# A change to a kernel

A Trainium2 kernel in raw Bass. Each change is traced through the code before it is run; then its result is given, and at the end why.

## The inputs

From the reference program:

~~~python
kernel_name = 'mk_early_fusion_embed_d4_tok_img768_r4_b00562'
~~~

The reference program's inputs, by name, type and shape:

~~~text
x: float32 [16, 3, 84, 84]
x_txt: int32 [16, 77]
L0_tok_conv_w: float32 [192, 3, 16, 16]
L0_tok_conv_b: float32 [192]
L0_tok_pos_table: float32 [1024, 192]
L0_txt_token_embeddings: float32 [50257, 192]
L0_attn_position_embeds: float32 [511, 192]
L0_attn_Wq: float32 [4, 48, 192]
L0_attn_Wk: float32 [4, 48, 192]
L0_attn_bk: float32 [768]
L0_attn_Wv: float32 [4, 48, 48]
L0_attn_bv: float32 [192]
L0_attn_r_kernel: float32 [192, 12, 64]
L0_attn_r_w_bias: float32 [12, 64]
L0_attn_r_r_bias: float32 [12, 64]
L0_attn_Wo: float32 [192, 192]
L0_attn_bo: float32 [192]
L0_attn_gamma: float32 [192]
L0_attn_beta: float32 [192]
L0_ffn_slots: float32 [64, 192]
L0_ffn_scale: float32 [64]
L0_ffn_fc1_weight: float32 [64, 192, 768]
L0_ffn_fc1_bias: float32 [64, 768]
L0_ffn_fc2_weight: float32 [64, 768, 192]
L0_ffn_fc2_bias: float32 [64, 192]
L0_ffn_norm_weight: float32 [192]
L1_attn_ln1_g: float32 [192]
L1_attn_ln1_b: float32 [192]
L1_attn_in_proj_w: float32 [192, 768]
L1_attn_conv_w: float32 [384, 4]
L1_attn_conv_b: float32 [384]
L1_attn_out_proj_w: float32 [384, 192]
L1_attn_ln2_g: float32 [192]
L1_attn_ln2_b: float32 [192]
L1_attn_qkv_w: float32 [192, 576]
L1_attn_qkv_b: float32 [576]
L1_attn_attn_proj_w: float32 [192, 192]
L1_attn_attn_proj_b: float32 [192]
L1_attn_ln3_g: float32 [192]
L1_attn_ln3_b: float32 [192]
L1_attn_ffn1_w: float32 [192, 768]
L1_attn_ffn1_b: float32 [768]
L1_attn_ffn2_w: float32 [768, 192]
L1_attn_ffn2_b: float32 [192]
L1_ffn_router_w: float32 [8, 192]
L1_ffn_w1: float32 [8, 512, 192]
L1_ffn_w2: float32 [8, 192, 512]
L2_attn_w_q: float32 [192, 768]
L2_attn_w_k: float32 [192, 768]
L2_attn_w_v: float32 [192, 768]
L2_attn_w_o: float32 [768, 192]
L2_attn_b_o: float32 [192]
L2_ffn_in_weight: float32 [768, 192]
L2_ffn_in_bias: float32 [768]
L2_ffn_out_weight: float32 [768, 192]
L3_attn_W_qkv: float32 [192, 576]
L3_attn_b_qkv: float32 [576]
L3_ffn_router_w: float32 [8, 192]
L3_ffn_w1: float32 [8, 192, 768]
L3_ffn_b1: float32 [8, 768]
L3_ffn_w2: float32 [8, 768, 192]
L3_ffn_b2: float32 [8, 192]
~~~

## The kernel

This version passes the check below. Parts that the changes do not touch are left out, as marked.

~~~python
from contextlib import ExitStack, contextmanager
import numpy as np
import concourse.bass as bass
from concourse import mybir
F32 = mybir.dt.float32
I32 = mybir.dt.int32
ACT = mybir.ActivationFunctionType
ALU = mybir.AluOpType
AX = mybir.AxisListType
NB = 16
T = 102
NPATCH = 25
D = 192
KD = 96
GB = 4
NG = NB // GB
TG = GB * T
HEADS = 12
HPU = 3
# ... lines 20 to 23 left out
NSLOT = 64
NE = 8
# ... lines 26 to 32 left out
VOCAB = 50257
KP = 768
EPS = 1e-5
YTC = 2 * (NSLOT * NB + NB)
TILE = 128
PICKS = 2 * NB
TILES = (2 * NB * T + NE * (TILE - 1)) // TILE
XRING, WRING, YRING, HRING = 7, 5, 4, 2
# ... lines 41 to 60 left out
    def one(self, name, by=1):
        self.turn[name] = self.turn.get(name, 0) + by
        return by
    def take(self, name, by=1):
# ... lines 65 to 88 left out
def build(nc, t, out, scratch, flat, notes):
    rows_in = nc.dram_tensor("rows_in", (T * NB, 2 * TILE), F32, kind="Internal").ap()
    rows_out = nc.dram_tensor("rows_out", (2 * T * NB + TILES * TILE, D), F32, kind="Internal").ap()
    ctx = ExitStack()
    with ctx:
        def sb(name, shape, dt=F32):
            return ctx.enter_context(nc.sbuf_tensor(name, shape, dt))
        sem = {}
        def signal(*names):
            for name in names:
                sem[name] = ctx.enter_context(nc.semaphore(name))
        KZ = sb("KZ", [128, 2, 6, TG])
        KT, HT = KZ[:, 0, :, :], KZ[:, 1, :, :]
        KALL = KZ[:].rearrange("p a k t -> p (a k) t")
        V = sb("V", [T, GB * HEADS * 64])
# ... lines 104 to 106 left out
        H = sb("H", [T, NB, D])
# ... lines 108 to 113 left out
        ON = [sb(f"ON{j}", [T, FF]) for j in range(2)]
# ... lines 115 to 138 left out
        XG, XTG = ([flat_kt[:, 2 * TILE * j:2 * TILE * (j + 1)] for j in js]
                   for js in (range(XRING), range(XRING, XRING + 2)))
        YO = [flat_ht[:, HRING * FF + j * D:HRING * FF + (j + 1) * D] for j in range(YRING)]
        HG = [flat_ht[:, j * FF:(j + 1) * FF] for j in range(HRING)]
        ONEHOT = [buf[0:T, 0:NB * TILE].rearrange("p (b s) -> p b s", b=NB) for buf in (V, flat_ht)]
        WORTH = AREA[0:T, 0:PICKS * 2 * TILES].rearrange("p (j n) -> p j n", j=PICKS)
        REACHED = AREA[0:T, PICKS * 2 * TILES:PICKS * (3 * TILES + 1)].rearrange("p (j n) -> p j n", j=PICKS)
        HIGH = flat_kt[0:T, 0:PICKS * TILES].rearrange("p (j n) -> p j n", j=PICKS)
        XS = [V[:].rearrange("p (b d) -> p b d", b=NB), SLOTS[0:T, 0:NB * D].rearrange("p (b d) -> p b d", b=NB)]
# ... lines 148 to 154 left out
        SL, SL2 = ON[0][0:NSLOT, D:2 * D], ON[1][0:NSLOT, D:2 * D]
# ... lines 156 to 159 left out
        expo = sb("expo", [128, 2, GB])
# ... lines 161 to 169 left out
        IDS = sb("IDS", [T - NPATCH, NB], I32)
# ... lines 171 to 174 left out
        ORDER = sb("ORDER", [T, NE])
        WT8 = AREA[0:NE, 2 * NB * T:3 * NB * T].rearrange("p (b t) -> p b t", b=NB)
        spare = [QT[:, j, NB * NE:TG] for j in range(6)]
        CUM = sb("CUM", [T, 3, 4 + NE])
# ... lines 179 to 181 left out
        PAST = spare[1][0:T, 0:TILES * NE].rearrange("p (n e) -> p n e", e=NE)
        EXPERT = spare[2][0:T, 0:TILES]
        CHOICE, EMPTY = spare[3][:, 0:TILES], spare[3][:, TILES:2 * TILES]
        TOKEN, TARGET = sb("TOKEN", [128, TILES], I32), sb("TARGET", [128, TILES], I32)
        EXPERTS = sb("EXPERTS", [1, TILES], I32)
        GATE = sb("GATE", [128, TILES])
        NAMES = sb("NAMES", [T, PICKS])
        SPILL = sb("SPILL", [128, TILES])
# ... lines 190 to 212 left out
        patchT = HT[:, :, 0:NB * NPATCH].rearrange("p k (b n) -> p k b n", b=NB)
        convT = KT[:, :, 0:D]
        posE = ON[0][0:NPATCH, 2 * D:4 * D].rearrange("p (a d) -> p a d", a=2)
        slS = sb("slS", [NSLOT, 1])
        early = sb("early", [128, 2 * NSLOT + D])
        slT = early[0:KD, 0:2 * NSLOT].rearrange("p (k s) -> p k s", k=2)
        nw0 = early[0:T, 2 * NSLOT:]
        BEFORE, WITHIN = early[0:T, 0:T], early[0:T, 2 * NSLOT:2 * NSLOT + TILE]
        STEPS34 = early[0:T, 2 * NSLOT + TILE:2 * NSLOT + TILE + TILES + 1]
        fb2 = sb("fb2", [KD, 2, NSLOT])
        a1 = area()
        XALL = a1(KD, 2, NB * T)
        win1, wout1 = a1(KD, 2, 2 * INNER), a1(128, CT3, D)
        cw1, cb1 = a1(128, CT3, KCONV), a1(128, CT3)
        g1 = a1(KD, 3, 2)
        b1 = a1(KD, 3, 2)
        wqkv1, wqk1 = a1(KD, 2, 3 * D), a1(KD, 2, 2 * 384)
        bqk1, bv1 = a1(128, 6), a1(T, D)
        wp1, bp1 = a1(128, 3, D), a1(T, D)
        wf1, bf1, wf2, bf2 = a1(KD, 2, FF), a1(128, FT), a1(128, FT, D), a1(T, D)
        rt1 = sb("rt1", [KD, 2, NE])
        a2 = area()
        a2(KD, 2, NB * T)
        wq2, wk2, wv2 = a2(KD, 2, FF), a2(KD, 2, FF), a2(KD, 2, FF)
        wo2, bo2 = a2(128, 6, D), a2(T, D)
        wi2, bi2, wu2 = a2(KD, 2, FF), a2(128, FT), a2(128, FT, D)
        wqkv3, bqk3, bv3 = a2(KD, 2, 3 * D), a2(KD, 4), a2(T, D)
        decay = a2(T, T)
        rt3, bb1, bb2 = a2(KD, 2, NE), a2(128, NE, FT), a2(NE, D)
        psum = [ctx.enter_context(nc.psum_tensor(f"bank{k}", [128, 512], F32)) for k in range(8)]
        for k in range(8):
            signal(f"bank_full{k}", f"bank_free{k}")
        for r in range(WRING):
            signal(f"expert_in{r}", f"expert_used{r}")
        for r in range(XRING):
            signal(f"gathered{r}")
        for r in range(YRING):
# ... lines 250 to 256 stand in the diff
               "xn_ready", "xn_taken",
               "xt_ready",
               "xt_copied",
               "scores_ready",
               "probs_in", "probs_ready",
               "sums_ready",
               "exp_ready",
               "pr_ready", "pr_stored", "pos_loaded0", "pos_loaded1", "pos_used",
               "conv_ready", "gate_ready", "gated",
               "slot_in", "yt_ready", "yt_padded",
               "fc1_loaded0", "fc1_loaded1", "fc2_loaded0", "fc2_loaded1",
               "fc1_used0", "fc1_used1", "fc2_used0", "fc2_used1",
               "rows_ready", "rows_stored", "mask_ready", "experts_known", "places_ready", "gates_ready",
               "onehot_ready", "tokens_known", "targets_known", "tables_ready", "second_loaded",
               "y_ready", "y_loaded", "moe_done", "halves_cleared", "values_ready", "values_taken", "scaled",
               "attn0_done", "attn1_done",
               "router_ready", "out_ready", "out_stored")
        block = ctx.enter_context(nc.Block())
        def head(buf, h, per_tile, dk, cols):
            unit, j = h // HPU, h % HPU
            p = (unit % per_tile) * (128 // per_tile)
            return buf[p:p + dk, (unit // per_tile) * HPU + j, cols]
        def cols(bb):
            return slice(bb * T, (bb + 1) * T)
# ... lines 281 to 283 left out
        SCORES, VALUES = (SBANKS + XBANKS[:1], SBANKS), (OBANKS[:1] + XBANKS[1:], OBANKS[:1])
        def av_place(dv, h):
            if dv == 16:
                return 32 * (h % 4), 32, h // 4, 0
            return 64 * (h % 2), 64, h // 2 % 3, h // 6
        def av_filled(dv, unit):
            return unit % (UPB if dv == 16 else UPB // 2) == (UPB if dv == 16 else UPB // 2) - 1
        def by_head(dv):
            width = 32 if dv == 16 else dv
            return V[:, 0:GB * HEADS * width].rearrange("p (h d) -> p h d", d=width)
        def fills(dv):
            return 1 if dv == 16 else 2
        def fill_of(dv, n):
            return n // (UPB // fills(dv))
        def proj_step(bb, i):
            return min(UPB * bb + UPB + 6 + i, STEPS - 1)
        @block.sync
        def _(sp):
            at = Count("sp", notes)
            def load(dst, src, name):
                sp.dma_start(dst, src).then_inc(sem[name], at.one(name, 16))
            sp.sem_inc(sem["pr_stored"], at.one("pr_stored", 64))
            at.one("pos_used")
            load(patchT, t["patchT"], "patches_loaded")
# ... lines 308 to 313 stand in the diff
                for w, name in ((wq0, "Wq"), (wk0, "Wk")):
                    tiles = w[rows, g // 2, :].rearrange("p (j two d) -> p j two d", j=HPU, two=2)
                    load(tiles[:, :, g % 2, :], t[name][g].rearrange("i (j d) -> i j d", j=HPU), "w0_loaded")
                load(wv0[rows, g // 2, (g % 2) * 48:(g % 2) * 48 + 48], t["Wv"][g], "w0_loaded")
            load(rker, t["r_kernel"].rearrange("(k p) n -> p k n", p=KD), "w0_loaded")
            load(posT, t["posT"].rearrange("(k p) n -> p k n", p=KD), "w0_loaded")
            load(wo0, t["Wo"], "w0_loaded")
# ... lines 321 to 328 stand in the diff
                    sp.wait_ge(sem[f"fc1_used{half}"], q // 2)
                sp.dma_start(S1[half][0:KD], t["fc1"][four, 0:KD].rearrange("s p k f -> p s k f")
                             ).then_inc(sem[f"fc1_loaded{half}"], 16)
                sp.dma_start(S1[half][KD:KD + 1, :, 0, :], t["fc1"][four, KD:KD + 1, 0].rearrange("s p f -> p s f")
                             ).then_inc(sem[f"fc1_loaded{half}"], 16)
                if q < 2:
                    sp.dma_start(S2[half], t["fc2"][four].rearrange("s p f d -> p s f d")
                                 ).then_inc(sem[f"fc2_loaded{half}"], 16)
            fill_quad(0)
            with at.loop(sp, NG) as g:
                for bb in range(GB):
                    here = scratch[bass.ds(g * GB + bb, 1)].rearrange("o t n -> (o t) n")
                    sp.wait_ge(sem["pr_ready"], at.take("pr_ready"))
                    for r0, r1 in ROW_PARTS:
                        sp.dma_start(here[r0:r1], PR[bb % 2][r0:r1].rearrange("p h n -> p (h n)")
                                     ).then_inc(sem["pr_stored"], at.one("pr_stored", 16))
                    sp.wait_ge(sem["pr_stored"], at.now("pr_stored"))
                    if bb < 2:
                        sp.wait_ge(sem["pos_used"], at.now("pos_used"))
                    else:
                        sp.wait_ge(sem["pos_used"], at.take("pos_used"))
                    row = HEADS * NREL
                    for r0, r1 in ROW_PARTS:
                        shifted = bass.AP(tensor=flat.tensor,
# ... lines 353 to 357 left out
            def load_area(pieces, name):
                for dst, src, p in pieces:
                    load(dst, t[src].rearrange("(k p) n -> p k n", p=p) if p else t[src], name)
# ... lines 361 to 365 left out
            sp.wait_ge(sem["area_cleared"], 1)
            load_area(((win1, "in_proj", KD), (wout1, "out_proj", 128), (wqkv1, "qkv1", KD), (wp1, "proj1", 0),
                       (wf1, "ffn1", KD), (wf2, "ffn2", 128), (cw1, "conv1_w", 0), (cb1, "conv1_b", 0),
                       (g1, "ln_g", 0), (b1, "ln_b", 0), (bv1, "v1_b", 0), (bp1, "proj1_b", 0),
                       (bf1, "ffn1_b", 0), (bf2, "ffn2_b", 0)), "w1_loaded")
            for q in range(2):
                for u in range(UPB):
                    load(bqk1[32 * u:32 * u + 16, 3 * q:3 * q + 3], t["qk1_b"][q, u], "w1_loaded")
# ... lines 374 to 377 left out
            def store_rows(layer):
                for g in range(NG):
                    sp.wait_ge(sem["rows_ready"], at.take("rows_ready"))
                    for c0, c1, to in ((0, D, 0), (TILE, D, D)):
# ... lines 382 to 386 left out
            def load_experts(w1, n):
                sp.wait_ge(sem["experts_known"], at.take("experts_known"))
                for i in range(TILES):
# ... lines 390 to 393 left out
                    rows = w1[bass.ds(e, 1)].rearrange("o p k f -> (o p k) f")
# ... lines 395 to 399 left out
                for r in range(WRING):
                    if r != (TILES - 1) % WRING:
                        at.one(f"expert_used{r}")
            def load_outputs():
                for r in range(YRING):
                    sp.wait_ge(sem[f"scattered{r}"], at.take(f"scattered{r}", 16 * len(range(r, TILES, YRING))))
# ... lines 406 to 410 left out
            load_area(((wq2, "q2", KD), (wk2, "k2", KD), (wv2, "v2", KD), (wo2, "o2", 128),
                       (wi2, "in2", KD), (wu2, "up2", 128), (wqkv3, "qkv3", KD), (rt3, "router3", KD),
                       (bo2, "o2_b", 0), (bi2, "in2_b", 0), (bqk3, "qk3_b", 0), (bv3, "v3_b", 0),
                       (decay, "decay", 0), (bb1, "m3b1", 0), (bb2, "m3b2", 0)), "w2_loaded")
# ... lines 415 to 417 left out
            sp.wait_ge(sem["moe_done"], 1)
            sp.dma_start(second_weights(FT), t["m3w2"].rearrange("e p f d -> p e (f d)")
                         ).then_inc(sem["second_loaded"], 16)
            store_rows(1)
            load_experts(t["m3w1"], FF)
            load_outputs()
            with at.loop(sp, NG) as g:
                sp.wait_ge(sem["out_ready"], at.take("out_ready"))
                for p0, p1 in ROW_PARTS:
                    sp.dma_start(out[p0:p1, bass.ds(g * GB, GB), :], H[p0:p1, bass.ds(g * GB, GB), :]
                                 ).then_inc(sem["out_stored"], at.one("out_stored", 16))
            sp.wait_ge(sem["out_stored"], 2 * 16 * NG)
        @block.gpsimd
        def _(pool):
            at = Count("pool", notes)
            def step(ins):
                ins.then_inc(sem["pool_step"], at.one("pool_step"))
                pool.wait_ge(sem["pool_step"], at.now("pool_step"))
            pool.dma_start(IDS[:], t["ids"]).then_inc(sem["ids_loaded"], 16)
            for w in (wq0, wk0, wv0):
                pool.memset(w, 0.0).then_inc(sem["w0_cleared"], 1)
            step(pool.memset(ident[:], 0.0))
            step(pool.affine_select(out=ident[:], in_=ident[:], compare_op=ALU.not_equal, fill=1.0, base=0,
# ... lines 441 to 463 stand in the diff
                                   ALU.pow).then_inc(sem["power_out"], at.one("power_out"))
            power(1, NSLOT, 1)
            def powers(n):
                for _ in range(n):
                    power(0)
            def probabilities():
                for n in range(UNITS):
                    pool.wait_ge(sem["sums_ready"], at.take("sums_ready"))
                    p = PB[n % 4][:, 0:HPU, :]
                    scale = RCU[:, n % 4, 0:HPU].unsqueeze(2).to_broadcast([T, HPU, T])
                    pool.tensor_tensor(p, p, scale, ALU.mult).then_inc(sem["probs_ready"], 1)
            def dispatch_powers():
                power(0)
                power(1)
            powers(1)
            pool.wait_ge(sem["power_out"], at.now("power_out"))
            for half in range(2):
# ... lines 481 to 486 stand in the diff
                powers(1)
            dispatch_powers()
            probabilities()
            powers(1)
            pool.wait_ge(sem["attn0_done"], 1)
            pool.memset(YTB[0:KD, :, NSLOT * NB:], 0.0).then_inc(sem["yt_padded"], 1)
            pool.memset(YTB[KD:KD + 1, 0, :], 1.0).then_inc(sem["yt_padded"], 1)
            pool.wait_ge(sem["yt_padded"], 2)
            with at.loop(pool, NG - 1):
                dispatch_powers()
            pool.wait_ge(sem["fc1_used1"], QUADS // 2)
            pool.wait_ge(sem["fc2_used1"], QUADS // 2)
            step(pool.iota(STEPS34, pattern=[[1, TILES + 1]], base=0, channel_multiplier=0,
                           allow_small_or_imprecise_dtypes=True))
            step(pool.iota(WITHIN, pattern=[[1, TILE]], base=0, channel_multiplier=0,
                           allow_small_or_imprecise_dtypes=True))
            step(pool.tensor_scalar(WITHIN, WITHIN, 1.0 / TILE, -1.0, ALU.mult, ALU.add))
            pool.affine_select(out=BEFORE, in_=ones[0:T, 0:T], compare_op=ALU.is_ge, fill=0.0, base=-1,
                               pattern=[[1, T]], channel_multiplier=-1).then_inc(sem["tables_ready"], 1)
            pool.memset(bqk1, 0.0).then_inc(sem["area_cleared"], 1)
            pool.wait_ge(sem["area_cleared"], 1)
            step(pool.memset(wqk1, 0.0))
            pool.wait_ge(sem["w1_loaded"], 16 * W1_LOADS)
            for k in range(2):
                for q in range(2):
                    dst = wqk1[:, k, q * 384:(q + 1) * 384].rearrange("p (j u d) -> p u j d", j=HPU, d=32)
                    src = wqkv1[:, k, q * D:(q + 1) * D].rearrange("p (u j d) -> p u j d", j=HPU, d=16)
                    last = pool.tensor_copy(dst[:, :, :, 0:16], src)
            last.then_inc(sem["padded"], 1)
# ... lines 516 to 539 left out
            def expert_rows(loads):
                pool.wait_ge(sem["places_ready"], at.take("places_ready"))
                pool.tensor_tensor(WORTH[:, :, TILES:2 * TILES], HIGH, GATES.unsqueeze(2).to_broadcast([T, PICKS, TILES]),
                                   ALU.mult).then_inc(sem["gates_ready"], 1)
                def gather(i):
                    pool.indirect_dma_start(XG[i % XRING], None, rows_in,
                                            bass.IndirectOffsetOnAxis(ap=TOKEN[:, i:i + 1], axis=0),
                                            bounds_check=NB * T - 1, oob_is_err=False
# ... lines 548 to 553 left out
                for i in range(TILES):
                    pool.wait_ge(sem["y_ready"], at.take("y_ready"))
                    pool.indirect_dma_start(rows_out, bass.IndirectOffsetOnAxis(ap=TARGET[:, i:i + 1], axis=0),
                                            YO[i % YRING], None,
                                            bounds_check=2 * NB * T + TILES * TILE - 1, oob_is_err=False
                                            ).then_inc(sem[f"scattered{i % YRING}"], 16)
                    if i + XRING < TILES:
# ... lines 561 to 565 left out
            for r in range(YRING):
                pool.wait_ge(sem[f"scattered{r}"], 16 * len(range(r, TILES, YRING)))
# ... lines 568 to 577 left out
        def _(dve):
# ... lines 579 to 581 left out
            def step(ins):
                ins.then_inc(sem["vector_step"], at.one("vector_step"))
                dve.wait_ge(sem["vector_step"], at.now("vector_step"))
            def give(ins, name):
                ins.then_inc(sem[name], at.one(name))
            def full(k):
                dve.wait_ge(sem[f"bank_full{k}"], at.take(f"bank_full{k}"))
                return psum[k]
# ... lines 590 to 609 left out
            def layernorm(src, dst, eps=EPS, name=None, stats=None):
# ... lines 611 to 614 left out
                for bb in range(GB):
                    last = ts(dst(bb), src(bb), MV[:, bb, 0:1], RS[:, bb:bb + 1], ALU.subtract, ALU.mult)
# ... lines 617 to 623 left out
            def group(buf, g):
                return buf[:, bass.ds(g * GB, GB), :]
# ... lines 626 to 634 left out
            def a_of(g):
                return lambda bb: XA[:, bass.ds(g * GB + bb, 1), :].rearrange("p o d -> p (o d)")
            def h_of(g):
                return lambda bb: H[:, bass.ds(g * GB + bb, 1), :].rearrange("p o d -> p (o d)")
# ... lines 639 to 684 left out
                        last = dve.tensor_copy(v5[:, first:first + per, 0:dv], src)
                    else:
                        for j in range(per // HEADS):
                            last = tt(v5[:, first + j * HEADS:first + (j + 1) * HEADS, 0:dv],
                                      src[:, j * HEADS:(j + 1) * HEADS, :],
                                      bias.rearrange("p (h d) -> p h d", d=dv), ALU.add)
                    free(last, k)
            def pairs(consume):
                for first in range(0, GB, 2):
                    k = at.bank(OBANKS)
                    o = full(k)
                    last = None
                    for bb in (first, first + 1):
                        last = consume(bb, o[0:T, (bb - first) * D:(bb - first + 1) * D])
                    free(last, k)
            for k in SBANKS + OBANKS:
                dve.sem_inc(sem[f"bank_free{k}"], at.one(f"bank_free{k}"))
            dve.sem_inc(sem["pos_used"], at.one("pos_used"))
            def unit_slots():
                dve.wait_ge(sem["slots_loaded"], 16 * 5)
                step(dve.tensor_tensor_reduce(out=SL2, in0=SL, in1=SL, scale=1.0, scalar=0.0,
                                              op0=ALU.mult, op1=ALU.add, accum_out=SM[0:NSLOT, 0:1]))
                power(ts(VE[0:NSLOT, 0:1], SM[0:NSLOT, 0:1], 1.0, None, ALU.mult))
# ... lines 708 to 724 stand in the diff
                if isinstance(g, int) and g == 0:
                    dve.wait_ge(sem["xn_taken"], at.now("xn_ready"))
                else:
                    dve.wait_ge(sem["yt_ready"], at.now("yt_ready"))
                    at.one("yt_ready")
                x, ts_inv = XND[par], TS[par]
                for bb in range(GB):
                    last = ts(X1[:, bb, :], h_of(g)(bb), MV[:, bb, 0:1], RS[:, bb:bb + 1], ALU.subtract, ALU.mult)
                step(last)
                give(tt(x[:], X1[:], spread(nw0[:]), ALU.mult), "xn_ready")
                dve.wait_ge(sem["xn_ready"], at.now("xn_ready"))
                for bb in range(GB):
                    last = dve.tensor_tensor_reduce(out=X1[:, bb, :], in0=x[:, bb, :], in1=x[:, bb, :],
                                                    scale=1.0, scalar=0.0, op0=ALU.mult, op1=ALU.add,
                                                    accum_out=SM[:, bb:bb + 1])
                step(last)
                power(ts(VE[:], SM[:], 1.0, None, ALU.mult))
                step(ts(ts_inv[:], RS[:], EPS, None, ALU.max))
                step(dve.reciprocal(ts_inv[:], ts_inv[:]))
            dve.wait_ge(sem["w0_loaded"], W0_LOADS)
# ... lines 745 to 750 stand in the diff
                values(V, 16, bv0)
                attention(16, True, lambda bb, o, k: free(tt(a_of(g)(bb), o, a_of(g)(bb), ALU.add), k))
                layernorm(a_of(g), a_of(g), eps=1e-9)
# ... lines 754 to 761 stand in the diff
            def dispatch(par):
                k = at.bank(OBANKS)
                o = full(k)[0:T, 0:GB * NSLOT].rearrange("p (b s) -> p b s", b=GB)
                free(tt(LG4, o, wide(TS[par][:], NSLOT), ALU.mult), k)
                give(dve.tensor_reduce(MX[:], LG4, AX.X, ALU.max), "slot_in")
                dve.wait_ge(sem["slot_in"], at.now("slot_in"))
                give(tt(CW, LG4, wide(MX[:], NSLOT), ALU.subtract), "probs_in")
                dve.wait_ge(sem["probs_in"], at.now("probs_in"))
                k = at.bank(SBANKS)
                dve.wait_ge(sem["scores_ready"], at.take("scores_ready"))
                o = psum[k][0:NSLOT, 0:TG].rearrange("p (b t) -> p b t", b=GB)
                step(dve.tensor_reduce(MX[0:NSLOT, :], o, AX.X, ALU.max))
                give(tt(DP, o, wide(MX[0:NSLOT, :], T), ALU.subtract), "probs_in")
                dve.wait_ge(sem["exp_ready"], at.take("exp_ready"))
                step(dve.tensor_reduce(SM[:], CW, AX.X, ALU.add))
                step(dve.reciprocal(RC[:], SM[:]))
                give(tt(CW, CW, wide(RC[:], NSLOT), ALU.mult), "slot_in")
                dve.wait_ge(sem["exp_ready"], at.take("exp_ready"))
                step(dve.tensor_reduce(SM[0:NSLOT, :], DP, AX.X, ALU.add))
                step(dve.reciprocal(RC[0:NSLOT, :], SM[0:NSLOT, :]))
                give(tt(DP, DP, wide(RC[0:NSLOT, :], T), ALU.mult), "slot_in")
            with at.loop(dve, NG // 2 - 1) as i:
                for par in range(2):
# ... lines 785 to 797 left out
            def output_columns(q):
                k = at.bank(OBANKS)
                o = full(k)[0:KD, 0:2 * 128].rearrange("p (m s b) -> p m s b", m=2, s=RING)
                for m in range(2):
                    s = slice(q * RING, q * RING + RING)
                    last = tt(Y2T[:, m, s, :], o[:, m, :, 0:NB], wide(fb2[:, m, s], NB), ALU.add)
# ... lines 804 to 811 left out
            for first in range(0, NB, 2):
                k = at.bank(OBANKS)
                o = full(k)[0:T, 0:2 * D].rearrange("p (b d) -> p b d", b=2)
                free(tt(H[:, first:first + 2, :], H[:, first:first + 2, :], o, ALU.add), k)
            dve.wait_ge(sem["padded"], 1)
# ... lines 817 to 843 left out
            def attend_1(g):
                values(V, 16, bv1)
# ... lines 846 to 849 left out
            def mlp_1(g):
                pairs(lambda bb, o: tt(a_of(g)(bb), a_of(g)(bb), o, ALU.add))
                step(tt(group(H, g), group(H, g), group(XA, g), ALU.add))
# ... lines 853 to 875 left out
            def logits(g):
                k = at.bank(OBANKS)
                o = full(k)[0:T, 0:GB * NE].rearrange("p (b e) -> p b e", b=GB)
                free(dve.tensor_copy(LG[:, bass.ds(g * GB, GB), :], o), k)
# ... lines 880 to 886 left out
            def best_two():
                dve.wait_ge(sem["tables_ready"], 1)
                order = ORDER[:].unsqueeze(1).to_broadcast([T, NB, NE])
# ... lines 890 to 905 left out
            def places(layer):
# ... lines 907 to 913 left out
                step(ts(SHARES, o[:, NB * NE:NB * NE + NE], 1.0 / TILE, None, ALU.mult))
                step(tt(MORE, wide(SHARES, 13), STEPS34[:, 0:13].unsqueeze(1).to_broadcast([T, NE, 13]), ALU.is_gt))
                step(dve.tensor_reduce(CUM[:, 0, 4:], MORE, AX.X, ALU.add))
                step(tt(CUM[:, 1, 4:], CUM[:, 0, 4:], CUM[:, 0, 3:3 + NE], ALU.add))
                step(tt(CUM[:, 2, 4:], CUM[:, 1, 4:], CUM[:, 1, 2:2 + NE], ALU.add))
                step(tt(FULL8, CUM[:, 2, 4:], CUM[:, 2, 0:NE], ALU.add))
                step(tt(PAST, wide(STEPS34[:, 0:TILES], NE), FULL8.unsqueeze(1).to_broadcast([T, TILES, NE]),
                        ALU.is_ge))
                step(dve.tensor_reduce(EXPERT, PAST, AX.X, ALU.add))
                give(ts(EXPERTS[:], EXPERT[0:1], float(NE - 1), None, ALU.min), "experts_known")
                step(tt(FULL8, FULL8, CUM[:, 0, 4:], ALU.subtract))
                ranks = o[:, 0:NB * NE].rearrange("p (b e) -> p b e", b=NB)
                free(stt(E1[3], ranks, 1.0 / TILE, FULL8.unsqueeze(1).to_broadcast([T, NB, NE]), ALU.mult, ALU.add), k)
# ... lines 927 to 929 left out
                steps = STEPS34.unsqueeze(1).to_broadcast([T, PICKS, TILES + 1])
                step(tt(REACHED, wide(PLACE, TILES + 1), steps, ALU.is_ge))
                give(tt(HIGH, REACHED[:, :, 0:TILES], REACHED[:, :, 1:TILES + 1],
                        ALU.subtract), "places_ready")
                dve.wait_ge(sem["places_ready"], at.now("places_ready"))
                step(tt(WORTH[:, :, 0:TILES], HIGH, wide(NAMES[:], TILES), ALU.mult))
# ... lines 936 to 938 left out
                for c in range(2):
                    for half in range(2):
                        b = slice(half * (NB // 2), (half + 1) * (NB // 2))
                        give(tt(ONEHOT[c][:, b, :], wide(by_pick(PLACE, c)[:, b], TILE),
                                WITHIN.unsqueeze(1).to_broadcast([T, NB // 2, TILE]), ALU.is_equal), "onehot_ready")
                k = at.bank(OBANKS)
                o = full(k)
                named = o[:, 0:TILES]
                step(ts(CHOICE, named, float(NB * T + 1), float(-NB * T), ALU.is_ge, ALU.mult))
                step(tt(CHOICE, CHOICE, named, ALU.add))
                give(ts(TOKEN[:], CHOICE, -1.0, 0.0, ALU.add, ALU.max), "tokens_known")
                step(stt(EMPTY, named, 0.0, SPILL[:], ALU.is_equal, ALU.mult))
                give(stt(TARGET[:], named, -1.0, EMPTY, ALU.add, ALU.add), "targets_known")
                free(dve.tensor_copy(GATE[:], o[:, TILES:2 * TILES]), k)
            def experts():
                def turned_rows(i):
                    k = at.bank(SBANKS)
                    free(dve.tensor_copy(XTG[i % 2], full(k)[:, 0:2 * TILE]), k)
# ... lines 957 to 963 left out
                for i in range(TILES + 2):
                    if i < TILES:
# ... lines 966 to 970 left out
            def add_outputs(g):
                for c in range(2):
                    step(tt(group(H, g), group(H, g), group(YB[c], g), ALU.add))
# ... lines 974 to 993 left out
            dve.wait_ge(sem["w2_loaded"], 16 * W2_LOADS)
            def prepare_a2(g):
                add_outputs(g)
                layernorm(h_of(g), xn, name="xn_ready")
                step(tt(group(H, g), group(H, g), spread(bo2), ALU.add))
            def attend_2(g):
                values(V, 64, None)
# ... lines 1001 to 1003 left out
            def attend_3(g):
                for first in range(0, GB, 2):
                    k = at.bank(OBANKS)
                    o = full(k)
                    for bb in (first, first + 1):
                        last = tt(V[:, bb * D:(bb + 1) * D], o[0:T, (bb - first) * D:(bb - first + 1) * D],
# ... lines 1010 to 1013 left out
                free(stt(PT[0][:], o, float(np.float32(1) / np.sqrt(np.float32(D))),
# ... lines 1015 to 1027 left out
            for first in range(0, NB, 2):
                k = at.bank(OBANKS)
                o = full(k)[0:T, 0:2 * D].rearrange("p (b d) -> p b d", b=2)
                free(tt(H[:, first:first + 2, :], H[:, first:first + 2, :], o, ALU.add), k)
# ... lines 1032 to 1037 left out
        def _(act):
# ... lines 1039 to 1042 left out
            def full(k):
                act.wait_ge(sem[f"bank_full{k}"], at.take(f"bank_full{k}"))
                return psum[k]
# ... lines 1046 to 1050 left out
            def turned(dst, scale=None, bias=None):
                for part in range(2):
                    k = at.bank(XBANKS)
                    src = full(k)[0:KD, 0:TG]
                    if scale is None:
                        free(activation(dst[:, part, :], src, ACT.Copy), k)
                    else:
                        free(activation(dst[:, part, :], src, ACT.Identity, scale=scale[:, part:part + 1],
# ... lines 1059 to 1064 left out
            def expert_hidden(n, func, bias=None):
                if bias is not None:
                    act.wait_ge(sem["experts_known"], at.now("experts_known") + 2)
                for i in range(TILES):
                    if bias is not None:
                        e = act.value_load(EXPERTS[0:1, i:i + 1], min_val=0, max_val=NE - 1)
                    for j in range(2):
                        k = at.bank(FBANKS)
                        src = full(k)
                        dst = HG[i % HRING][:, j * (n // 2):(j + 1) * (n // 2)]
                        if bias is None:
                            free(activation(dst, src[:, 0:n // 2], func), k)
                            continue
                        for m in range(n // 2 // 128):
                            c = slice(m * 128, (m + 1) * 128)
                            last = activation(dst[:, c], src[:, c], func,
# ... lines 1081 to 1104 left out
            act.wait_ge(sem["constants_ready"], 1)
# ... lines 1106 to 1108 left out
            act.wait_ge(sem["w0_loaded"], W0_LOADS)
# ... lines 1110 to 1137 left out
            with at.loop(act, NG // 2) as i:
                for g in (2 * i, 2 * i + 1):
# ... lines 1140 to 1144 left out
                    free(activation(CT[:, bass.ds(g * GB, GB), :], src, ACT.Copy), k)
# ... lines 1146 to 1150 left out
                    activation(YT[:, 0, :, bass.ds(g * GB, GB)], src[:, 0], ACT.Copy)
                    free(activation(YT[:, 1, :, bass.ds(g * GB, GB)], src[:, 1], ACT.Copy), k)
# ... lines 1153 to 1165 left out
            act.wait_ge(sem["w1_loaded"], 16 * W1_LOADS)
            act.wait_ge(sem["padded"], 1)
# ... lines 1168 to 1176 left out
            with at.loop(act, NG) as g:
                turned(XT, g1[:, 1, :], b1[:, 1, :])
                for dst in range(3):
                    k = at.bank(XBANKS)
                    free(activation(QT[:, dst, :], full(k)[:, 0:TG], ACT.Identity, scale=-0.25,
                                    bias=bqk1[:, dst:dst + 1]), k)
# ... lines 1183 to 1201 left out
            act.wait_ge(sem["w2_loaded"], 16 * W2_LOADS)
# ... lines 1203 to 1216 left out
            with at.loop(act, NG) as g:
                turned(XT)
                for dst in range(4):
                    k = at.bank(XBANKS)
                    free(activation((QT, KT)[dst // 2][0:KD, dst % 2, :], full(k)[0:KD, 0:TG], ACT.Identity,
                                    bias=bqk3[:, dst:dst + 1]), k)
# ... lines 1223 to 1228 left out
            expert_hidden(FF, ACT.Gelu, lambda e, m: bb1[:, bass.ds(e, 1), m])
        @block.tensor
        def _(pe):
# ... lines 1232 to 1242 left out
            def product(dst, pieces):
                for n, (lhsT, rhs) in enumerate(pieces):
                    last = pe.matmul(dst, lhsT, rhs, start=n == 0, stop=n == len(pieces) - 1)
                    if n == 0 and len(pieces) > 1:
                        say_taken(last)
                return last
# ... lines 1249 to 1273 left out
            def pairs(pieces):
                out = []
                for first in range(0, GB, 2):
                    k, p = claim(OBANKS)
                    for bb in (first, first + 1):
                        last = product(p[0:T, (bb - first) * D:(bb - first + 1) * D], pieces(bb))
                    out.append(filled(last, k))
                return out
            def mlp(tiles, w1, x, w2):
                tokens = []
                for m in range(tiles):
                    k, p = claim(FBANKS)
                    last = product(p[:, 0:TG], [(w1[:, part, m * 128:(m + 1) * 128], x(part)) for part in range(2)])
# ... lines 1287 to 1296 left out
            def attention(per_tile, dv, wo, v_moved, pos=None):
# ... lines 1298 to 1333 left out
                        k = places[f % len(places)]
                        if n == 0:
                            moved(*v_moved)
                        moved(pt_moved[n])
                        if f >= len(places) and (unit == 0 or av_filled(dv, unit - 1)):
                            taken(f - len(places))
                        for j in range(HPU):
                            h = HPU * unit + j
                            row, rows, tile, _ = av_place(dv, h)
                            last = pe.matmul(psum[k][row:row + rows, cols(tile)],
                                             by_head(dv)[:, bb * HEADS + h, :], PT[n % 2][:, j, :],
                                             start=True, stop=True)
                        if av_filled(dv, unit):
                            last.then_inc(sem["values_ready"], 1)
                    n = s - 3
                    if 0 <= n < UNITS:
                        pe.wait_ge(sem["probs_ready"], at.take("probs_ready"))
                        k, p = claim(TBANKS)
                        for j in range(HPU):
                            last = pe.transpose(p[0:T, cols(j)], PB[n % 4][:, j, :], ident[0:T, 0:T])
                        pt_moved[n] = filled(last, k)
                    if pos and s in POS_STEPS:
                        pos(2 + POS_STEPS.index(s) // 3, 2 * (POS_STEPS.index(s) % 3), 2)
# ... lines 1357 to 1367 stand in the diff
            pe.wait_ge(sem["xn_ready"], at.take("xn_ready"))
            k, p = claim(XBANKS)
            for part in range(2):
                last = pe.transpose(p[0:KD, part * NSLOT:(part + 1) * NSLOT], SL2[:, part * KD:(part + 1) * KD],
                                    ident[0:NSLOT, 0:NSLOT])
            filled(last, k)
            fresh.append(True)
            pe.wait_ge(sem["w0_loaded"], W0_LOADS)
            r_moved = []
            for p6 in range(6):
                k, p = claim(TBANKS)
                r_moved.append(filled(product(p[:, 0:NREL], [(rker[:, part, p6 * 128:(p6 + 1) * 128],
                                                              posT[:, part, :]) for part in range(2)]), k))
            moved(*r_moved[-2:])
            pe.wait_ge(sem["halves_cleared"], at.take("halves_cleared", 2))
            with at.loop(pe, NG) as g:
                xt()
                v_moved = []
                for first in range(0, GB, 2):
                    k, p = claim(OBANKS)
                    for bb in (first, first + 1):
                        for part in range(2):
                            c = (bb - first) * D + part * KD
# ... lines 1391 to 1415 left out
            with at.loop(pe, NG // 2):
                for x in XND:
# ... lines 1418 to 1420 left out
                    for bb in range(GB):
                        last = product(p[0:T, bb * NSLOT:(bb + 1) * NSLOT], token_rows(XT, bb, slT, 0, NSLOT))
# ... lines 1423 to 1528 left out
            pe.wait_ge(sem["w1_loaded"], 16 * W1_LOADS)
            pe.wait_ge(sem["padded"], 1)
            def zeros_there(n):
                pe.wait_ge(sem["halves_cleared"], at.take("halves_cleared", n))
            def convolution_in():
                at.first_banks()
                xt()
                for c in range(CT3):
                    k, p = claim(SBANKS)
                    filled(product(p[:, 0:TG], two(win1, c * 128, (c + 1) * 128)), k)
                    k, p = claim(TBANKS)
                    filled(product(p[:, 0:TG], two(win1, INNER + c * 128, INNER + (c + 1) * 128)), k)
# ... lines 1541 to 1552 left out
            with at.loop(pe, NG) as g:
                xt()
                qk = []
                for dst in range(6):
                    k, p = claim(XBANKS)
                    qk.append(filled(product(p[:, 0:TG], two(wqk1, dst * 128, (dst + 1) * 128)), k))
# ... lines 1559 to 1564 left out
            def router_inputs(w, layer):
                for g in range(NG):
                    xt(XS[layer][:, g * GB:(g + 1) * GB, :], in_twos)
                    k, p = claim(OBANKS)
                    for bb in range(GB):
                        last = product(p[0:T, bb * NE:(bb + 1) * NE], token_rows(XT, bb, w, 0, NE))
# ... lines 1571 to 1581 left out
            def tables():
                k, p = claim(OBANKS)
                pe.wait_ge(sem["gates_ready"], at.take("gates_ready"))
                for j in range(PICKS):
                    if j % (NB // 2) == 0:
                        pe.wait_ge(sem["onehot_ready"], at.take("onehot_ready"))
                    last = pe.matmul(p[:, 0:2 * TILES], ONEHOT[j // NB][:, j % NB, :], WORTH[:, j, :],
                                     start=j == 0, stop=j == PICKS - 1)
                filled(last, k)
            def experts(n, layer):
# ... lines 1592 to 1598 left out
                def turn(i):
# ... lines 1600 to 1602 left out
                    say_used(pe.transpose(p[:, 0:TILE], XG[r][:, 0:TILE], ident[:]))
                    turns[i] = filled(pe.transpose(p[:, TILE:2 * TILE], XG[r][:, TILE:2 * TILE], ident[:]), k)
                def first(i):
# ... lines 1606 to 1611 left out
                    for m in range(per):
                        c = slice(m * 128, (m + 1) * 128)
                        for j, (k, p) in enumerate(banks):
                            pe.matmul(p[:, c], w_all[:, (j * per + m) * 128:(j * per + m + 1) * 128], x[:, 0:TILE],
                                      start=True, stop=False)
                        both = [pe.matmul(p[:, c], w_half[64 * j:64 * j + 64, c], x[64 * j:64 * j + 64, TILE:2 * TILE],
# ... lines 1618 to 1620 left out
                def second(i):
# ... lines 1622 to 1624 left out
                    for f in range(2 * per):
                        last = pe.matmul(p[:, 0:D], HG[i % HRING][:, f * 128:(f + 1) * 128],
                                         w2[:, bass.ds(e, 1), f * D:(f + 1) * D].rearrange("p o d -> p (o d)"),
# ... lines 1628 to 1630 left out
                for i in range(TILES + 1):
                    if i < TILES:
                        first(i)
                    if i + 1 < TILES:
# ... lines 1635 to 1637 left out
            router_inputs(rt1, 0)
# ... lines 1639 to 1646 left out
            pe.wait_ge(sem["w2_loaded"], 16 * W2_LOADS)
            pe.wait_ge(sem["halves_cleared"], at.take("halves_cleared", 2))
            with at.loop(pe, NG) as g:
                xt()
                qk = []
                for w in (wq2, wk2):
                    for p6 in range(6):
                        k, p = claim(XBANKS)
                        qk.append(filled(product(p[:, 0:TG], two(w, p6 * 128, (p6 + 1) * 128)), k))
                v_moved = []
                for bb in range(GB):
                    for c in range(0, FF, 2 * D):
                        k, p = claim(OBANKS)
                        v_moved.append(filled(product(p[0:T, 0:2 * D], token_rows(XT, bb, wv2, c, c + 2 * D)), k))
# ... lines 1661 to 1665 left out
            with at.loop(pe, NG) as g:
                xt()
                qk = []
                for dst in range(4):
                    k, p = claim(XBANKS)
                    qk.append(filled(product(p[0:KD, 0:TG], two(wqkv3, dst * KD, (dst + 1) * KD)), k))
# ... lines 1672 to 1674 left out
                for bb in range(GB):
                    last = product(p[0:T, cols(bb)], [(KT[0:KD, part, cols(bb)], QT[0:KD, part, cols(bb)])
                                                      for part in range(2)])
                moved(*v_moved, filled(last, k))
                pairs(lambda bb: [(PT[0][:, bb, :], V[:, bb * D:(bb + 1) * D])])
# ... lines 1680 to 1696 left out
def laid_out(i):
# ... lines 1698 to 1706 left out
    patches = x.transpose(1, 3, 5, 0, 2, 4).reshape(KP // 128, 128, NB, NPATCH).transpose(1, 0, 2, 3)
# ... lines 1708 to 1715 left out
    t = {
        "patchT": patches,
        "convT": a["L0_tok_conv_w"].reshape(D, KP).T.reshape(KP // 128, 128, D).transpose(1, 0, 2),
        "pos_rows": a["L0_tok_pos_table"][pos_ids], "conv_b": rows(a["L0_tok_conv_b"], NPATCH),
        "ids": ids, "words": a["L0_txt_token_embeddings"],
# ... lines 1721 to 1726 left out
        "slots": a["L0_ffn_slots"], "slot_scale": a["L0_ffn_scale"][:, None],
        "norm_weight": rows(a["L0_ffn_norm_weight"]),
        "fc2_bias": a["L0_ffn_fc2_bias"].reshape(NSLOT, 2, KD).transpose(2, 1, 0),
# ... lines 1730 to 1741 left out
        "router1": a["L1_ffn_router_w"].T.reshape(2, KD, NE).transpose(1, 0, 2),
# ... lines 1743 to 1771 left out
~~~

## The check

Each version is built for the chip and then run in the instruction-level simulator with its race detector on. The run must end, and the outputs must be finite and agree with the reference within bounds. A version can fail by a data race, a semaphore race, a deadlock, NaN or inf, wrong values, a read of memory that it has not written, or a refusal by the build. The simulator fills memory that was never written with NaN and refuses most reads of bytes that still belong to an earlier tile. The race detector takes semaphore waits and drains, with what follows from them, as order. Queue order serves between TensorE's matmuls and transposes, except in the row-tile case below; on another engine it does not order a compute instruction's write after an earlier compute instruction's read, whatever the distance. It also counts as data races, when nothing orders them, two engines on one PSUM bank and 32-partition quadrant, reads included; two matmuls from different row tiles of one tiling mode into one bank and quadrant; and two Pool instructions in which different Q7 cores both read or both write the same 16 partitions, the cores being counted from each operand's start partition. A wait on an engine's compute instruction covers its earlier compute instructions. Most reads of SBUF or PSUM bytes last written under another tensor's name are refused, padding included.

## Change 1, to the kernel above

~~~diff
--- before.py
+++ after.py
@@ -250,7 +250,7 @@
             signal(f"scattered{r}")
         signal("patches_loaded", "ids_loaded", "words_loaded", "w0_loaded", "w1_loaded", "w2_loaded",
                "slots_loaded",
-               "constants_ready", "area_cleared", "w0_cleared", "padded",
+               "constants_ready", "rows_cleared", "area_cleared", "w0_cleared", "padded",
                "vector_step", "pool_step",
                "vector_passed", "tensor_passed",
                "power_in", "power_out",
@@ -308,6 +308,8 @@
             load(convT, t["convT"], "patches_loaded")
             load(posE[:, 0, :], t["pos_rows"], "patches_loaded")
             load(posE[:, 1, :], t["conv_b"], "patches_loaded")
+            for dst, name in ((SL, "slots"), (slS, "slot_scale"), (nw0, "norm_weight"), (fb2, "fc2_bias"), (rt1, "router1")):
+                load(dst if name == "slots" else dst[:], t[name], "slots_loaded")
             sp.wait_ge(sem["w0_cleared"], 3)
             for g in range(4):
                 rows = slice((g % 2) * 48, (g % 2) * 48 + 48)
@@ -321,8 +323,6 @@
             for dst, name in ((rw0, "r_w_bias"), (rr0, "r_r_bias"), (bk0, "bk"), (bv0, "bv"), (bo0, "bo"),
                               (gamma0, "gamma"), (beta0, "beta")):
                 load(dst, t[name], "w0_loaded")
-            for dst, name in ((SL, "slots"), (slS, "slot_scale"), (nw0, "norm_weight"), (fb2, "fc2_bias"), (rt1, "router1")):
-                load(dst if name == "slots" else dst[:], t[name], "slots_loaded")
             def fill_quad(q):
                 half, four = q % 2, slice(RING * q, RING * q + RING)
                 if q >= 2:
@@ -441,23 +441,17 @@
                                     pattern=[[-1, 128]], channel_multiplier=1))
             pool.memset(ones[:], 1.0)
             pool.memset(expo[:, 0, :], -0.5)
-            pool.memset(expo[:, 1, :], 0.5)
-            pool.memset(H[:], 0.0).then_inc(sem["constants_ready"], 1)
+            pool.memset(expo[:, 1, :], 0.5).then_inc(sem["constants_ready"], 1)
             pool.wait_ge(sem["constants_ready"], 1)
+            pool.wait_ge(sem["rows_cleared"], 1)
             pool.wait_ge(sem["ids_loaded"], 16)
-            for b in range(NB):
-                pool.indirect_dma_start(H[NPATCH:, b, :], None, t["words"],
-                                        bass.IndirectOffsetOnAxis(ap=IDS[:, b:b + 1], axis=0),
-                                        bounds_check=VOCAB - 1, oob_is_err=False
-                                        ).then_inc(sem["words_loaded"], 16)
-            pool.memset(V[:], 0.0)
-            for e in range(NE):
-                pool.memset(ORDER[:, e:e + 1], float(NE - e))
-            pool.iota(NAMES[:], pattern=[[NB * T, 2], [1, NB]], base=1, channel_multiplier=NB,
-                      allow_small_or_imprecise_dtypes=True)
-            pool.iota(SPILL[:], pattern=[[TILE, TILES]], base=2 * NB * T + 1, channel_multiplier=1,
-                      allow_small_or_imprecise_dtypes=True)
-            pool.memset(CUM[:], 0.0).then_inc(sem["constants_ready"], 1)
+            def words(first, past):
+                for b in range(first, past):
+                    pool.indirect_dma_start(H[NPATCH:, b, :], None, t["words"],
+                                            bass.IndirectOffsetOnAxis(ap=IDS[:, b:b + 1], axis=0),
+                                            bounds_check=VOCAB - 1, oob_is_err=False
+                                            ).then_inc(sem["words_loaded"], 16)
+            words(0, NB // 2)
             def power(half, rows=T, width=GB):
                 pool.wait_ge(sem["power_in"], at.take("power_in"))
                 pool.tensor_tensor(RS[0:rows, 0:width], VE[0:rows, 0:width], expo[0:rows, half, 0:width],
@@ -481,6 +475,14 @@
                 pool.memset(KZ[64 - 64 * half:128 - 64 * half, half, :, :], 0.0
                             ).then_inc(sem["halves_cleared"], at.one("halves_cleared"))
             pool.wait_ge(sem["halves_cleared"], at.now("halves_cleared"))
+            words(NB // 2, NB)
+            for e in range(NE):
+                pool.memset(ORDER[:, e:e + 1], float(NE - e))
+            pool.iota(NAMES[:], pattern=[[NB * T, 2], [1, NB]], base=1, channel_multiplier=NB,
+                      allow_small_or_imprecise_dtypes=True)
+            pool.iota(SPILL[:], pattern=[[TILE, TILES]], base=2 * NB * T + 1, channel_multiplier=1,
+                      allow_small_or_imprecise_dtypes=True)
+            step(pool.memset(CUM[:], 0.0))
             with at.loop(pool, NG - 1):
                 powers(1)
                 probabilities()
@@ -708,17 +710,19 @@
                 step(ts(MX[0:NSLOT, 0:1], RS[0:NSLOT, 0:1], EPS, None, ALU.max))
                 step(dve.reciprocal(RC[0:NSLOT, 0:1], MX[0:NSLOT, 0:1]))
                 give(ts(SL2, SL, RC[0:NSLOT, 0:1], slS[:, 0:1], ALU.mult, ALU.mult), "xn_ready")
+            dve.memset(H[:], 0.0).then_inc(sem["rows_cleared"], 1)
+            step(dve.memset(V[:], 0.0))
+            dve.wait_ge(sem["rows_cleared"], 1)
             dve.wait_ge(sem["patches_loaded"], 64)
             dve.wait_ge(sem["constants_ready"], 1)
             step(tt(posE[:, 0, :], posE[:, 0, :], posE[:, 1, :], ALU.add))
-            for first in range(0, NB, 2):
-                if first == 10:
-                    unit_slots()
+            for g in range(NG):
                 k = at.bank(OBANKS)
-                o = full(k)[0:NPATCH, 0:2 * D].rearrange("p (b d) -> p b d", b=2)
-                for j in range(2):
-                    last = tt(H[0:NPATCH, first + j, :], o[:, j, :], posE[:, 0, :], ALU.add)
+                o = full(k)
+                for j in range(GB):
+                    last = tt(H[0:NPATCH, g * GB + j, :], o[32 * j:32 * j + NPATCH, 0:D], posE[:, 0, :], ALU.add)
                 free(last, k)
+            unit_slots()
             def prepare_d(g, par):
                 statistics(h_of(g))
                 power(ts(VE[:], MV[:, :, 1], 1.0 + EPS, EPS * EPS, ALU.mult, ALU.add))
@@ -745,6 +749,7 @@
             for w in (rw0, rr0):
                 give(ts(w, w, -0.125, None, ALU.mult), "scaled")
             def prepare_a0(g):
+                dve.wait_ge(sem["words_loaded"], 16 * (GB if isinstance(g, int) else NB))
                 layernorm(h_of(g), xn, name="xn_ready")
                 step(tt(group(XA, g), XN[:], spread(bo0), ALU.add))
             def attend_0(g):
@@ -754,8 +759,6 @@
                 step(tt(group(XA, g), group(XA, g), spread(gamma0), ALU.mult))
                 step(tt(group(XA, g), group(XA, g), spread(beta0), ALU.add))
                 step(tt(group(H, g), group(H, g), group(XA, g), ALU.add))
-            dve.wait_ge(sem["words_loaded"], 16 * NB)
-            dve.wait_ge(sem["constants_ready"], 2)
             prepare_a0(0)
             in_turns(prepare_a0, attend_0, lambda: prepare_d(0, 0))
             mark("attn0_done")
@@ -1357,11 +1360,12 @@
                 at.one("values_taken", fills(dv) * GB)
                 at.one("exp_ready", len(banks))
             pe.wait_ge(sem["patches_loaded"], 64)
-            for first in range(0, NB, 2):
+            for g in range(NG):
                 k, p = claim(OBANKS)
-                for j in range(2):
-                    last = product(p[0:NPATCH, j * D:(j + 1) * D],
-                                   [(patchT[:, n, first + j, :], convT[:, n, :]) for n in range(KP // 128)])
+                for n in range(KP // 128):
+                    for j in range(GB):
+                        last = pe.matmul(p[32 * j:32 * j + NPATCH, 0:D], patchT[:, n, g * GB + j, :], convT[:, n, :],
+                                         start=n == 0, stop=n == KP // 128 - 1)
                 f = filled(last, k)
             moved(f)
             pe.wait_ge(sem["constants_ready"], 1)
~~~

### Trace

1. Hunks in order.
 - Signals: `rows_cleared` is added.
 - Sync: the five `slots_loaded` loads move ahead of `sp.wait_ge(sem["w0_cleared"], 3)`.
 - Pool: the H and V memsets leave. The first `constants_ready` increment moves to the `expo` memset and the second is gone. A wait on `rows_cleared` is added. The word gathers become `words(0, NB // 2)`, and `words(NB // 2, NB)` follows `halves_cleared`. ORDER, NAMES, SPILL and CUM are written after that, closed by `step`.
 - Vector: it clears H and V. The patch loop has four trips and reads quadrants of one bank, and `unit_slots()` comes after it.
 - Vector, `prepare_a0`: it waits on `words_loaded` itself. The waits `words_loaded` 16*NB and `constants_ready` 2 before it are removed.
 - Tensor: the patch matmuls put four images into the four quadrants of one bank.

2. Moved loads. Could SL, slS, nw0, fb2 or rt1 overlap something still live? SL is `ON[0][0:NSLOT, D:2 * D]` and posE is `ON[0][0:NPATCH, 2 * D:4 * D]`, so their columns are disjoint. nw0 is in `early`, while slS, fb2 and rt1 are tensors of their own. The `early` tables BEFORE, WITHIN and STEPS34 are written much later, after `fc1_used1`. Five loads give 80, and the reader waits `16 * 5`, the full total. Nothing suspicious remains.

3. H clear. `dve.memset(H[:], 0.0).then_inc(sem["rows_cleared"], 1)` is the only increment, so the value is 1. Pool waits for 1 before the first gather into `H[NPATCH:, b, :]`. Vector waits for 1 before `tt(H[0:NPATCH, ...])`. Both writes after the memset are therefore ordered. V is cleared under `step`, so the later vector writes by `values` follow it, and the tensor engine's reads follow those writes. Is there a cycle? Vector's memset waits on nothing from Pool, and Pool's `expo` memset waits on nothing from vector, so both proceed.

4. `constants_ready` now ends at 1. The printed waits are Pool 1, vector 1, scalar `act.wait_ge(sem["constants_ready"], 1)` and tensor 1. The one printed wait for 2 is removed. `ones` and `expo` precede the increment on Pool, and a wait on an engine's compute instruction covers its earlier compute instructions, so they are covered.

5. ORDER, NAMES, SPILL and CUM. Pool ends this group with `step(pool.memset(CUM[:], 0.0))`, which waits for it. Vector's first reader is `best_two`, which opens with `dve.wait_ge(sem["tables_ready"], 1)`. That increment comes from the `affine_select` much later on Pool. ORDER, NAMES and SPILL are earlier Pool instructions than CUM, so they are covered too. All four are separate `sb` tensors that no printed earlier line touches. Closed by the `tables_ready` wait.

6. Patch matmuls. For g=0, n=0, j runs 0 to 3 with outputs `p[0:25]`, `p[32:57]`, `p[64:89]` and `p[96:121]`, columns 0 to 191, each with `start=True`. Does the second start clear the first group's bits? The Trainium skill's PSUM page says a `first_mm` clears the bank only over the 32-partition quadrants written, and that groups in different quadrants are independent. So n=1..5 accumulate in four separate quadrants. The contraction is all 128 partitions for every matmul, so there are no different row tiles. The bank holds 192 of 512 columns. For g=3 the images are 12 to 15, within NB=16.

7. Vector side of that loop. `o[32 * j:32 * j + NPATCH, 0:D]` is in PSUM and posE is in SBUF at partition 0. There is one PSUM input and one SBUF input, so the rule on two SBUF inputs in different quadrants does not apply, and at most one PSUM tensor is read. Each access has 25 partitions from a multiple of 32. `full(k)` waits for the last matmul of the group, which covers the earlier 23. Both sides now take four OBANKS turns in place of eight, so they agree. The length of OBANKS is left out, but both rotate from the same start. The line closing the read is `free(last, k)`.

8. `unit_slots` after the loop: vector signals `power_in`, and Pool answers with `power(1, NSLOT, 1)` once past `rows_cleared` and `ids_loaded`. The tensor engine finishes four groups, does `moved(f)`, then waits `xn_ready`. Vector can reach `unit_slots` because those four groups fill without it beyond its `free` calls. No cycle appears.

9. Second half of the gathers. Pool does `powers(1)` (answering `prepare_a0(0)`), waits, clears the KZ halves and issues gathers 8 to 15. `prepare_a0(0)` waits only for 64, and gathers 0 to 7 can deliver 128, so Pool is released. The next `prepare_a0`, with a loop variable, waits for 16*16 = 256, which all sixteen gathers reach. No deadlock.

10. What does the wait for 64 prove? Vector executes `dve.wait_ge(sem["words_loaded"], 16 * (GB if isinstance(g, int) else NB))`, for g=0 that is 64. Pool issued b=0..7 back to back in `words(0, NB // 2)` with no wait between, each `.then_inc(sem["words_loaded"], 16)`. Eight DMAs can be in flight on one semaphore, total 128. Next, `layernorm(h_of(g), ...)` reads H for b=0..3 over all 102 rows, which needs gathers 0 to 3 in full.

11. Does issue order rescue it? The DMA page says that nothing orders DMAs across the 16 engines, and that with two DMAs in flight on one semaphore a wait for the earlier total can pass on the later one's early completions; it asks for one semaphore per in-flight slot. Worked case: gathers 0 to 2 give 48, gather 3 gives 10 of 16, and gather 4 gives 6. The value is 64, and parts of H for b=3 are still the zeros of the memset. So increments of gathers 4 to 7 can meet this wait.

12. Does any other wait cover gathers 0 to 3 before the read? Vector's earlier waits are `rows_cleared`, `patches_loaded`, `constants_ready`, `slots_loaded`, `power_out` and `w0_loaded`. None follows a gather's completion, since Pool itself never waits on `words_loaded` in the printed lines. The removed `dve.wait_ge(sem["words_loaded"], 16 * NB)` was the full total and had no such ambiguity. The suspicion stands.

13. Weighing. The remaining hunks hold: quadrant groups, `rows_cleared`, the table writes. The partial wait on a shared DMA semaphore is a wait that different increments can meet, and the same hole leaves the H read unordered with the gathers. The first is met at the wait itself, before the read. A semaphore race is the forecast. The main doubt is whether the checker takes gathers on one Pool queue as completing in order.

Verdict before the run: it fails with a semaphore race (chance of passing: 17 in 100).

### Result

The version failed with a semaphore race.

~~~text
SemaphoreRace: DVE (I-3104) waits for semaphore $139 words_loaded >= 64, which can be met by Pool (I-2046) (incremented it to 16), Pool (I-2049) (incremented it to 32), Pool (I-2052) (incremented it to 48), Pool (I-2055) (incremented it to 64) and also by Pool (I-2058) (incremented it to 80), Pool (I-2061) (incremented it to 96), Pool (I-2064) (incremented it to 112), Pool (I-2067) (incremented it to 128): on hardware the wait may pass after either.
~~~

## Trying a fix

Steps 10 to 12 found it. Pool I-2046 to I-2055, reaching 16 to 64, fit gathers 0 to 3; I-2058 to I-2067, reaching 80 to 128, fit gathers 4 to 7. All eight come from `words(0, NB // 2)`, so DVE I-3104 must count 128.

~~~diff
--- before.py
+++ after.py
@@ -750,5 +750,5 @@
                 give(ts(w, w, -0.125, None, ALU.mult), "scaled")
             def prepare_a0(g):
-                dve.wait_ge(sem["words_loaded"], 16 * (GB if isinstance(g, int) else NB))
+                dve.wait_ge(sem["words_loaded"], 16 * (NB // 2 if isinstance(g, int) else NB))
                 layernorm(h_of(g), xn, name="xn_ready")
                 step(tt(group(XA, g), XN[:], spread(bo0), ALU.add))
~~~

The first wait becomes 128, the whole of gathers 0 to 7. Gathers 8 to 15 follow Pool's `powers(1)`, whose `power_in` comes from vector's layernorm after this wait, so their increments are ordered after it. The later wait takes all 256. Pool issues the first eight without needing that answer, so no cycle arises. What remains is a fault hidden behind the first, in the quadrant reads or in left-out lines. Chance of passing: 86 in 100.

The patched version passed the check.

The run confirms that 128, the full total of the first eight gathers, is accepted; the patched version was not run on a chip. The patch cures the fault. It gives up the overlap of gathers 4 to 7 with group 0's `layernorm`; a second semaphore for the gathers after the first `GB` would keep it. The forecast's `power_in` from `layernorm` rests on left-out lines. No run tested the other hunks alone.

## Why change 1 failed

The deciding rule comes from the message and the Trainium skill's DMA page alike: with several DMAs in flight on one semaphore, a partial total does not say which have landed. That page has every SWDGE engine post its own +1.

The passing kernel was protected by `dve.wait_ge(sem["words_loaded"], 16 * NB)`, the full total.

A chip could be harmed: the page reports stale reads measured on trn2 in this pattern. Here `layernorm` could read rows of `H` still zero from the memset (not run).

The trace in hindsight. The cause was reached before the run, and steps 10 and 11 decided it.

Step 12 is false in its list: "Vector's earlier waits are `rows_cleared`, `patches_loaded`, `constants_ready`, `slots_loaded`, `power_out` and `w0_loaded`". `bank_full` through `full(k)`, `bank_free` through `free` and `vector_step` through `step` also precede. None of them follows a gather, so its conclusion holds.

Step 5's "first reader is `best_two`" and step 9's loop order rest partly on left-out lines.

The result settles step 13's doubt: Pool queue order was not taken as completion order. The unordered read of `H`, which step 13 names beside the semaphore race, was not reported in the patched version, whose wait takes in gathers 0 to 3 whole.

To carry over. When a wait on a DMA semaphore takes a partial total, look at every increment that the wait does not count. Each must be ordered after the wait or after the increments that it counts; if a later DMA that shares the semaphore can be in flight with the counted ones, and neither order holds, the partial total does not show that the earlier ones landed.
